# A change to a kernel

A Trainium2 kernel in raw Bass for eight cores. Each change is traced through the code before it is run; then its result is given, and at the end why.

## The inputs

From the reference program:

~~~python
kernel_name = 'mk_sandwich_d1_jaxref_1024_8fa582'
~~~

The reference program's inputs, by name, type and shape, before any split over the cores:

~~~text
L0_attn_x: float32 [8, 4096, 1024]
L0_ffn_slot_init: float32 [64, 1024]
L0_ffn_w1: float32 [2048, 512]
L0_ffn_b1: float32 [512]
L0_ffn_w2: float32 [512, 64]
L0_ffn_b2: float32 [64]
L0_ffn_tau: float32 [1]
L0_ffn_Wih: float32 [3072, 1024]
L0_ffn_Whh: float32 [3072, 1024]
L0_ffn_bih: float32 [3072]
L0_ffn_bhh: float32 [3072]
L0_ffn_wq: float32 [1024, 256]
L0_ffn_bq: float32 [256]
L0_ffn_wk: float32 [1024, 256]
L0_ffn_bk: float32 [256]
L0_ffn_wv: float32 [1024, 1024]
L0_ffn_bv: float32 [1024]
L0_ffn_ln_g: float32 [1024]
L0_ffn_ln_b: float32 [1024]
L0_ffn_wvp: float32 [1024, 1024]
L0_ffn_bvp: float32 [1024]
L0_ffn_wo: float32 [1024, 1024]
L0_ffn_bo: float32 [1024]
~~~

## The kernel

This version passes the check below. Parts that the changes do not touch are left out, as marked.

~~~python
import numpy as np
import ml_dtypes
import concourse.bass as bass
import concourse.mybir as mybir
from concourse.bass_utils import run_bass_kernel_spmd
from contextlib import ExitStack
F32 = mybir.dt.float32
BF16 = mybir.dt.bfloat16
AF = mybir.ActivationFunctionType
OP = mybir.AluOpType
AX = mybir.AxisListType.X
P = 128
NT = 32
NP = NT // 2
D = 1024
H = 512
NS = 64
DQ = 256
EPS = 1e-5
ROOT_EPS = EPS ** 0.5
NCORES = 8
NX1 = 5
GROUPS = (0, 1, 2, 3, 4, 6, 8, 10, 12, 16, 20, 24, 28, NT)
NX3 = 8
GC = 4
NW = 3
NSP = 4
NMID = 3
NCHUNK = 52
NG = NCHUNK // GC
ROWS = ("bhr", "bhz", "bhn", "bir", "biz", "bin", "bv", "g", "b", "bo")
NROW = 2 * len(ROWS) + 1
SELECT = {"r": ("bhr", "bir"), "z": ("bhz", "biz"), "hn": ("bhn",), "in": ("bin",), "bv": ("bv",),
          "g": ("g",), "b": ("b",), "bo0": 0, "bo1": 1, "b2": 2}
NSEL = len(SELECT)
def _build():
    nc = bass.Bass("TRN2", target_bir_lowering=False, dynamic_dma_scratch_size=4096)
    def din(name, shp, dt=F32):
        return nc.dram_tensor(name, shp, dt, kind="ExternalInput").ap()
    x_d = din("x", [NP, P, 2 * D])
    out_d = nc.dram_tensor("out", [NT * P, D], F32, kind="ExternalOutput").ap()
    w1a_d = din("w1a", [2, P, 2 * D])
    w1b_d = din("w1b", [2, P, 2 * D])
    w2_d = din("w2", [P, 4 * NS])
    b1_d = din("b1", [P, 4])
    tau_d = din("tau", [1])
    st_d = din("slotT", [P, 8 * NS])
    spk_d = din("slotP", [P, H])
    whh_d = din("whh", [3, 2, 2, P, 2 * D])
    wmid_d = din("wmid", [NG, 2, P, 2 * D])
    x2_d = nc.dram_tensor("x2", [NSP, P, 2 * D], F32, kind="Internal").ap()
    rows_d = din("rows", [NROW, H])
    bqk_d = din("bqk", [P, 12])
    cmat_d = din("c_mat", [P, 4 * P], BF16)
    ce2_d = din("c_e2", [P, NT])
    cps_d = din("c_ps", [P, P])
    csel_d = din("c_sel", [NS, NSEL * P], BF16)
    out_r = out_d.rearrange("(j p) c -> p j c", p=P)
    def row(ap, n, parts):
        return ap.rearrange("(o j) -> o j", o=1).broadcast_to((parts, n))
    es = ExitStack()
    with es:
        sbt = lambda name, shp, dt=F32: es.enter_context(nc.sbuf_tensor(name, shp, dt))
        sem = lambda name: es.enter_context(nc.semaphore(name))
        sb_x = sbt("sb_x", [P, NT * D])
        cmat = sbt("cmat", [P, 4 * P], BF16)
        c_e2 = sbt("ce2", [P, NT])
        alpha = sbt("alpha", [P, NT * NS], BF16)
        gh = sbt("gh", [P, 3 * H])
        sT = sbt("sT", [P, 8 * NS], BF16)
        w2 = sbt("w2_s", [P, 4 * NS], BF16)
        mv = sbt("mv", [P, NT * 2])
        nm = sbt("nm", [P, NT])
        r1 = sbt("r1", [P, NT])
        sq = sbt("sqs", [P, NT])
        s2 = sq
        vr = sbt("vr", [P, NT])
        r3 = vr
        half = sbt("half", [P, 4])
        nb = sbt("nb", [P, NT])
        tmp = sbt("tmp", [P, 8])
        smT = sbt("smT", [P, 8], BF16)
        smf = sbt("smf", [P, 8])
        b1c = sbt("b1c", [P, 4])
        hbias = sbt("hbias", [P, 4])
        brow = sbt("brow", [NS, H], BF16)
        csel = sbt("csel", [NS, NSEL * P], BF16)
        tau = sbt("tau_s", [P, 1])
        itau = sbt("itau", [P, 1])
        dnr = mv[:, 0:1]
        bn6 = sbt("bn6", [P, 24])
        bqk = sbt("bqk_s", [P, 12])
        wsl = sbt("wsl", [P, NW * GC * D], BF16)
        x1b = sbt("x1b", [P, NX1 * D], BF16)
        tri, upr, one, eye = (cmat[:, k * P:(k + 1) * P] for k in range(4))
        R0 = es.enter_context(nc.psum_tensor("R0", [P, D], F32))
        R1 = es.enter_context(nc.psum_tensor("R1", [P, D], F32))
        R2 = es.enter_context(nc.psum_tensor("R2", [P, D], F32))
        R3 = es.enter_context(nc.psum_tensor("R3", [P, D], F32))
        RR = [R0, R1, R2, R3]
        SI = R2[:, 0:H]
        XB = R2[:, H:D].bitcast(BF16)
        BA = R3[:, 0:H]
        BB = R3[:, H:D]
        SPARE = R0[:, H:D]
        DN = R1[:, 0:1]
        ea = ExitStack()
        sba = lambda name, shp, dt=F32: ea.enter_context(nc.sbuf_tensor(name, shp, dt))
        w1a = sba("w1a_s", [P, 8 * H], BF16)
        junk = sba("junk", [P, 2 * D], BF16)
        xT = sba("xT", [P, 2 * 8 * 2 * P], BF16)
        htb = sba("htb", [P, 4 * 2 * P], BF16)
        x3b = sba("x3b_s", [P, NX3 * D], BF16)
        db = sba("db", [P, 4 * NS])
        eb = db
        m8 = sba("m8", [P, 16])
        zb = sba("zb", [P, 4])
        rz = sba("rz", [P, 4])
        ea.close()
        w1b = x3b[:, 4 * D:4 * D + 8 * H]
        rowf = alpha[0:NS, 16 * NS:32 * NS].bitcast(F32)
        rowh = alpha[32:64, 8 * NS:16 * NS]
        xtail = sb_x[:, 24 * D:32 * D].bitcast(BF16)
        whh_at = (xtail[:, 0:8 * D], xtail[:, 8 * D:16 * D], wsl[:])
        em = ExitStack()
        sbm = lambda name, shp, dt=F32: em.enter_context(nc.sbuf_tensor(name, shp, dt))
        msl = sbm("msl", [P, NMID * GC * D], BF16)
        spk = x1b[:, 4 * D:5 * D].bitcast(F32)
        c_ps = sbm("cps", [P, P])
        aT = sbm("aT", [P, NP * P], BF16)
        siT = sbm("siT", [P, H], BF16)
        svd = sbm("svd", [P, D], BF16)
        snb = svd[:, 0:H]
        snT = svd[:, H:D]
        vb = siT
        svT = x1b[:, 4 * D:5 * D]
        svf = wsl[:, 8 * D:10 * D].bitcast(F32)
        qd = sbm("qd", [P, 2 * P], BF16)
        kTs = sbm("kTs", [P, 2 * NS], BF16)
        ebd = sbm("ebd", [P, P], BF16)
        ebT = sbm("ebT", [P, P], BF16)
        sm = sbm("smx", [P, 16])
        st3 = sbm("st3", [P, 4])
        em.close()
        pr = gh[:, 0:H]
        pz = gh[:, H:D]
        hn = gh[:, D:D + H]
        yv = pr
        def xs(j):
            return sb_x[:, j * D:(j + 1) * D]
        def x1s(j):
            return x1b[:, (j % NX1) * D:(j % NX1 + 1) * D]
        def x3s(j):
            return x3b[:, (j % NX3) * D:(j % NX3 + 1) * D]
        def pair(p):
            return sb_x[:, 2 * p * D:2 * (p + 1) * D]
        def slot(g):
            if NW <= g < NW + NSP:
                return pair(g - NW).bitcast(BF16)
            ten, k = ((wsl, g) if g < NW else (x1b, 0) if g == 7 else (msl, g - 8) if g < 11 else (wsl, g - 11))
            return ten[:, k * GC * D:(k + 1) * GC * D]
        def wch(c):
            return slot(c // GC)[:, (c % GC) * D:(c % GC + 1) * D]
        xTv = xT[:].rearrange("p (u c t k) -> p u c t k", u=2, t=2, k=P)
        s_xin = {a: sem(f"xin{a}") for a in (0, 1, *range(2, NT, 2))}
        s_wm = [sem(f"wm{g}") for g in range(NG)]
        s_whh = [[sem(f"whh{g}{u}") for u in range(2)] for g in range(3)]
        s_spill = [sem(f"spill{p}") for p in range(NSP)]
        s_back = [sem(f"back{p}") for p in range(NSP)]
        s_rows = [sem(f"rows{k}") for k in range(2)]
        (s_st, s_w1a, s_w1b, s_w2, s_cmat, s_e2, s_tau, s_b1, s_sel, s_bqk, s_spk, s_ps, s_out) = (
            sem(f"d_{n}") for n in ("st", "w1a", "w1b", "w2", "cmat", "e2", "tau", "b1", "sel", "bqk",
                                    "spk", "ps", "out"))
        s_set, s_r1, s_s2, s_r3, s_x3 = (sem(n) for n in ("set", "r1", "s2", "r3", "x3"))
        s_x1 = [sem("x1even"), sem("x1odd")]
        s_bn, s_agg, s_var, s_nb, s_x2, s_xT = (sem(n) for n in ("bn", "agg", "var", "nb", "x2", "xT"))
        s_top, s_low, s_dist, s_wgt, s_al = (sem(n) for n in ("top", "low", "dist", "wgt", "al"))
        s_smT, s_bhi, s_brow, s_itau, s_hbias = (sem(n) for n in ("smT", "bhi", "brow", "itau", "hbias"))
        s_cum, s_tr, s_hA, s_hB, s_lg, s_si, s_gate, s_c0 = (
            sem(n) for n in ("cum", "tr", "hA", "hB", "lg", "si", "gate", "c0"))
        s_sqc, s_sqx, s_gA, s_gB, s_exp, s_gh = (
            sem(n) for n in ("sqc", "sqx", "gA", "gB", "exp", "gh"))
        (s_dn, s_siT0, s_pr, s_pz, s_pn, s_alT, s_snT0, s_qk, s_sc, s_pv, s_ebT0, s_sco, s_gb, s_psm, s_yT0, s_pvp, s_po) = (sem("m_" + n) for n in ("dn", "siT0", "pr", "pz", "pn", "alT", "snT0", "qk", "sc", "pv", "ebT0", "sco",
                                          "gb", "psm", "yT0", "pvp", "po"))
        (s_siT, s_ebd0, s_gates, s_snT, s_qk1, s_soft, s_norm, s_yT, s_svT, s_mean, s_svd0) = (
            sem("m_" + n) for n in ("siT", "ebd0", "gates", "snT", "qk1", "soft", "norm", "yT", "svT", "mean", "svd0"))
        (s_tr_r, s_tr_z, s_tr_n, s_aT, s_eb, s_vb, s_msq, s_svf, s_svd1, s_yrs) = (
            sem("m_" + n) for n in ("tanh_r", "tanh_z", "tanh_n", "aT", "eb", "vb", "msq", "svf", "svd1",
                                    "yrs"))
        s_tp, s_tq, s_tv, s_ts, s_tf = (sem("t_" + n) for n in ("prod", "sqr", "var", "scale", "sum"))
        def group(j):
            return max(k for k, a in enumerate(GROUPS) if a <= j)
        def xin(j):
            return s_xin[j if j < 2 else j - j % 2]
        NQ = NT // 4
        LOAD_AT = {2: (2,), 4: (0, 1, 3), 5: (4, 5, 6), 7: (7,)}
        GATE_AT = {4: 0, 6: 1, 8: 2}
        turns = list(range(2 * NSP, NT)) + list(range(2 * NSP))
        def a_bank(i):
            return {NP - 3: R0[:, 0:H], NP - 2: R0[:, H:D], NP - 1: R1[:, H:D]}.get(i, BA)
        def b_bank(i):
            return R1[:, 0:H] if i == NP - 2 else BB
        def LG(i):
            return R0[:, 0:2 * NS] if i == NP - 1 else BA[:, 0:2 * NS]
        def by4(ap):
            return ap.rearrange("p (t s) -> p t s", s=NS)
        def sp_program(s):
            def load_x(a, n):
                o = a % 2 * D
                s.dma_start(out=sb_x[:, a * D:(a + n) * D], in_=x_d[a // 2, :, o:o + n * D]).then_inc(s_xin[a], 16)
            load_x(0, 1)
            load_x(1, 1)
            load_x(2, 2)
            load_x(4, 2)
            load_x(6, 2)
            s.wait_ge(s_w1a, 16)
            for a in range(8, 24, 2):
                load_x(a, 2)
            def spill(p):
                s.wait_ge(s_x2, 2 * p + 2)
                s.dma_start(out=x2_d[p], in_=pair(p)).then_inc(s_spill[p], 16)
            for g in range(2):
                s.wait_ge(s_gate, g + 1)
                load_x(24 + 4 * g, 2)
                load_x(26 + 4 * g, 2)
            for p in range(NSP):
                spill(p)
            s.dma_start(out=bqk[:], in_=bqk_d).then_inc(s_bqk, 16)
            s.wait_ge(s_cum, NT)
            s.dma_start(out=spk, in_=spk_d).then_inc(s_spk, 16)
            s.wait_ge(s_al, NP // 2)
            s.wait_ge(s_si, NT)
            s.wait_ge(s_sqx, NT)
            s.dma_start(out=c_ps[:], in_=cps_d).then_inc(s_ps, 16)
            for p in range(NSP):
                s.wait_ge(s_spill[p], 16)
                if p == 0:
                    s.wait_ge(s_pz, 2)
                elif p < 3:
                    s.wait_ge(s_pn, p)
                else:
                    s.wait_ge(s_qk, 1)
                s.wait_ge(s_wm[12], 16)
                s.dma_start(out=pair(p), in_=x2_d[p]).then_inc(s_back[p], 16)
            for u, j in enumerate(turns):
                s.wait_ge(s_tf, u + 1)
                s.dma_start(out=out_r[:, j, :], in_=xs(j)).then_inc(s_out, 16)
            s.wait_ge(s_out, 16 * NT)
        def pool_program(g):
            def load(name_sem, out, in_):
                g.dma_start(out=out, in_=in_).then_inc(name_sem, 16)
            def load_group(name_sem, out, in_):
                load(name_sem, out.rearrange("p (k c) -> p k c", c=2 * D), in_.rearrange("k p c -> p k c"))
            def load_whh(n):
                for u in range(2):
                    load_group(s_whh[n][u], whh_at[n][:, u * GC * D:(u + 1) * GC * D], whh_d[n, u])
            def stats_pow(k):
                a, b = GROUPS[k], GROUPS[k + 1]
                g.wait_ge(s_var, k + 1)
                g.tensor_tensor(r1[:, a:b], r1[:, a:b], half[:, 0:b - a], op=OP.pow).then_inc(s_r1, 1)
            def make_x1(j):
                if not 0 <= j < NT:
                    return
                if j in GROUPS:
                    g.wait_ge(s_r1, group(j) + 1)
                if j >= NX1:
                    g.wait_ge(s_cum, j - NX1 + 3)
                g.tensor_scalar(x1s(j), xs(j), nm[:, j:j + 1], r1[:, j:j + 1],
                                op0=OP.add, op1=OP.mult).then_inc(s_x1[j % 2], 1)
            def scale2(j):
                if not 0 <= j < NT:
                    return
                g.wait_ge(s_sqc, j + 1)
                g.tensor_tensor(s2[:, j:j + 1], s2[:, j:j + 1], half[:, 0:1], op=OP.pow).then_inc(s_s2, 1)
            def root3(j):
                if not 0 <= j < NT:
                    return
                g.wait_ge(s_sqx, j + 1)
                g.tensor_tensor(r3[:, j:j + 1], r3[:, j:j + 1], half[:, 0:1], op=OP.pow).then_inc(s_r3, 1)
            def make_x3(j):
                if not 0 <= j < NT:
                    return
                g.wait_ge(s_r3, j + 1)
                if j == 4:
                    g.wait_ge(s_c0, 1)
                if j >= NX3:
                    g.wait_ge(s_si, j - NX3 + 1)
                g.tensor_scalar(x3s(j), xs(j), nm[:, j:j + 1], r3[:, j:j + 1],
                                op0=OP.add, op1=OP.mult).then_inc(s_x3, 1)
            load(s_st, sT[:], st_d)
            g.memset(rowf, 0.0).then_inc(s_set, 1)
            g.memset(half[:], -0.5).then_inc(s_set, 1)
            g.memset(brow[:], 0.0).then_inc(s_set, 1)
            g.wait_ge(s_xin[0], 16)
            load_group(s_w1a, w1a[:], w1a_d)
            load_group(s_w1b, w1b, w1b_d)
            load(s_w2, w2[:], w2_d)
            g.wait_ge(s_set, 3)
            stats_pow(0)
            make_x1(0)
            stats_pow(1)
            make_x1(1)
            scale2(0)
            stats_pow(2)
            make_x1(2)
            scale2(1)
            stats_pow(3)
            make_x1(3)
            root3(0)
            make_x3(0)
            root3(1)
            scale2(2)
            stats_pow(4)
            make_x1(4)
            scale2(3)
            make_x3(1)
            make_x1(5)
            root3(2)
            make_x3(2)
            scale2(4)
            root3(3)
            load_whh(0)
            stats_pow(5)
            scale2(5)
            make_x1(6)
            root3(4)
            make_x1(7)
            make_x3(3)
            scale2(6)
            stats_pow(6)
            make_x3(4)
            make_x1(8)
            scale2(7)
            root3(5)
            make_x3(5)
            stats_pow(7)
            scale2(8)
            load_whh(1)
            root3(6)
            make_x1(9)
            make_x1(10)
            make_x3(6)
            root3(7)
            make_x3(7)
            scale2(9)
            scale2(10)
            make_x1(11)
            root3(8)
            stats_pow(8)
            make_x1(12)
            make_x3(8)
            make_x1(13)
            make_x1(14)
            scale2(11)
            root3(9)
            for q in range(1, NQ):
                for n in LOAD_AT.get(q, ()):
                    p = n - NW
                    if n == 7:
                        g.wait_ge(s_cum, NT)
                    elif p >= 0:
                        g.wait_ge(s_spill[p], 16)
                        g.wait_ge(s_sqx, 2 * p + 2)
                        g.wait_ge(s_x3, 2 * p + 2)
                    elif n < 2:
                        g.wait_ge(s_gate, 3)
                    load_group(s_wm[n], slot(n), wmid_d[n])
                root3(4 * q + 6)
                scale2(4 * q + 8)
                make_x3(4 * q + 5)
                make_x1(4 * q + 11)
                make_x3(4 * q + 6)
                if 4 * q + 12 < NT:
                    stats_pow(group(4 * q + 12))
                root3(4 * q + 7)
                scale2(4 * q + 9)
                make_x3(4 * q + 7)
                scale2(4 * q + 10)
                make_x1(4 * q + 12)
                make_x1(4 * q + 13)
                root3(4 * q + 8)
                make_x3(4 * q + 8)
                if q == 1:
                    load_whh(2)
                scale2(4 * q + 11)
                make_x1(4 * q + 14)
                root3(4 * q + 9)
            g.wait_ge(s_hA, NP)
            load_group(s_wm[8], slot(8), wmid_d[8])
            g.wait_ge(s_lg, NP)
            load_group(s_wm[9], slot(9), wmid_d[9])
            g.wait_ge(s_si, NT)
            load_group(s_wm[10], slot(10), wmid_d[10])
            for n in (11, 12):
                g.wait_ge(s_pr, n - 10)
                load_group(s_wm[n], slot(n), wmid_d[n])
            g.wait_ge(s_norm, 6)
            g.tensor_tensor(sm[:, 10:11], sm[:, 9:10], half[:, 0:1], op=OP.pow).then_inc(s_yrs, 1)
            for u, j in enumerate(turns):
                g.wait_ge(s_tq, u + 1)
                g.tensor_scalar(s2[:, j:j + 1], sq[:, j:j + 1], EPS, 1.0, op0=OP.add, op1=OP.mult).then_inc(s_tv, 1)
                g.wait_ge(s_tv, u + 1)
                g.tensor_tensor(s2[:, j:j + 1], s2[:, j:j + 1], half[:, 0:1], op=OP.pow).then_inc(s_ts, 1)
        def dve_program(v):
            def halves(j):
                if not 0 <= j < NT:
                    return
                b = bn6[:, (j % 2) * 12:(j % 2) * 12 + 12]
                v.wait_ge(xin(j), 16)
                v.bn_stats(b[:, 0:6], sb_x[:, j * D:j * D + H])
                v.bn_stats(b[:, 6:12], sb_x[:, j * D + H:(j + 1) * D]).then_inc(s_bn, 1)
            def moments(j):
                if not 0 <= j < NT:
                    return
                v.wait_ge(s_bn, j + 1)
                v.bn_aggr(mv[:, 2 * j:2 * j + 2], bn6[:, (j % 2) * 12:(j % 2) * 12 + 12]).then_inc(s_agg, 1)
            def scales(k):
                a, b = GROUPS[k], GROUPS[k + 1]
                mvp = mv[:, 2 * a:2 * b].rearrange("p (t k) -> p t k", k=2)
                v.wait_ge(s_agg, b)
                v.tensor_scalar(r1[:, a:b], mvp[:, :, 1], EPS, None, op0=OP.add)
                v.tensor_scalar(nm[:, a:b], mvp[:, :, 0], -1.0, None, op0=OP.mult).then_inc(s_var, 1)
                v.tensor_scalar(nb[:, a:b], mvp[:, :, 0], -1.0 / 32.0, ROOT_EPS / 32.0,
                                op0=OP.mult, op1=OP.add).then_inc(s_nb, 1)
            def make_x2(j):
                if not 0 <= j < NT:
                    return
                v.wait_ge(s_s2, j + 1)
                v.scalar_tensor_tensor(xs(j), RR[j % 2][:], s2[:, j:j + 1], xs(j),
                                       op0=OP.mult, op1=OP.add).then_inc(s_x2, 1)
            def evac_t(j):
                if not 0 <= j < NT:
                    return
                v.wait_ge(s_tr, j + 1)
                v.tensor_copy(xTv[:, j // 2 % 2, :, j % 2, :],
                              XB.rearrange("p (c k) -> p c k", k=P)).then_inc(s_xT, 1)
            def top8(i):
                if not 0 <= i < NP:
                    return
                v.wait_ge(s_lg, i + 1)
                if i == NP - 1:
                    v.wait_ge(s_dist, 2 * i)
                for t2 in range(2):
                    v.max(out=m8[:, 8 * t2:8 * t2 + 8], in_=LG(i)[:, t2 * NS:(t2 + 1) * NS]).then_inc(s_top, 1)
            def lower(i):
                if not 0 <= i < NP:
                    return
                for t2 in range(2):
                    o = (2 * (i % 2) + t2) * NS
                    v.wait_ge(s_top, 2 * i + t2 + 1)
                    v.tensor_scalar(db[:, o:o + NS], LG(i)[:, t2 * NS:(t2 + 1) * NS],
                                    m8[:, 8 * t2 + 7:8 * t2 + 8], -1e30, op0=OP.is_lt, op1=OP.mult).then_inc(s_low, 1)
            def distance(i):
                if not 0 <= i < NP:
                    return
                for t2 in range(2):
                    o = (2 * (i % 2) + t2) * NS
                    v.wait_ge(s_low, 2 * i + t2 + 1)
                    v.scalar_tensor_tensor(db[:, o:o + NS], LG(i)[:, t2 * NS:(t2 + 1) * NS],
                                           m8[:, 8 * t2:8 * t2 + 1], db[:, o:o + NS],
                                           op0=OP.subtract, op1=OP.add).then_inc(s_dist, 1)
            def weigh_sum(i):
                if 0 <= i < NP and i % 2:
                    v.wait_ge(s_exp, i // 2 + 1)
                    v.tensor_reduce(zb[:], by4(eb[:]), axis=AX, op=OP.add).then_inc(s_wgt, 1)
            def weigh_over(i):
                if 0 <= i < NP and i % 2:
                    v.wait_ge(s_wgt, 2 * (i // 2) + 1)
                    v.reciprocal(rz[:], zb[:]).then_inc(s_wgt, 1)
            def weigh(i):
                if 0 <= i < NP and i % 2:
                    k = i // 2
                    v.wait_ge(s_wgt, 2 * k + 2)
                    v.tensor_tensor(by4(alpha[:, 4 * k * NS:4 * (k + 1) * NS]), by4(eb[:]),
                                    rz[:].unsqueeze(2).broadcast_to((P, 4, NS)), op=OP.mult).then_inc(s_al, 1)
            def slot_mean():
                v.wait_ge(s_st, 16)
                v.tensor_reduce(smf[:], by4(sT[:]), axis=AX, op=OP.add).then_inc(s_smT, 1)
                v.wait_ge(s_smT, 1)
                v.tensor_scalar(smT[:], smf[:], 1.0 / NS, None, op0=OP.mult).then_inc(s_smT, 1)
            def bias_rows():
                v.wait_ge(s_set, 3)
                v.wait_ge(s_rows[0], 16)
                v.wait_ge(s_rows[1], 16)
                v.tensor_copy(brow[0:32, :], rowf[0:32, :]).then_inc(s_brow, 1)
                v.tensor_copy(rowh, rowf[32:64, :]).then_inc(s_bhi, 1)
                v.wait_ge(s_bhi, 1)
                v.tensor_tensor(brow[32:64, :], rowf[32:64, :], rowh, op=OP.subtract).then_inc(s_brow, 1)
            def tau_row():
                v.wait_ge(s_tau, 16)
                v.tensor_reduce(tmp[:, 0:1], tau[:], axis=AX, op=OP.max,
                                apply_absolute_value=True).then_inc(s_itau, 1)
                v.wait_ge(s_itau, 1)
                v.tensor_scalar(tmp[:, 1:2], tmp[:, 0:1], 0.1, None, op0=OP.add).then_inc(s_itau, 1)
                v.wait_ge(s_itau, 2)
                v.reciprocal(itau[:], tmp[:, 1:2]).then_inc(s_itau, 1)
            def hidden_bias():
                v.wait_ge(s_c0, 1)
                v.wait_ge(s_b1, 16)
                v.tensor_tensor(hbias[:], SI[:, 0:4], b1c[:], op=OP.add).then_inc(s_hbias, 1)
            slot_mean()
            halves(0)
            moments(0)
            scales(0)
            halves(1)
            moments(1)
            scales(1)
            bias_rows()
            halves(2)
            moments(2)
            scales(2)
            halves(3)
            moments(3)
            make_x2(0)
            scales(3)
            make_x2(1)
            halves(4)
            halves(5)
            moments(4)
            moments(5)
            scales(4)
            make_x2(2)
            evac_t(0)
            halves(6)
            moments(6)
            make_x2(3)
            halves(7)
            evac_t(1)
            tau_row()
            moments(7)
            make_x2(4)
            scales(5)
            halves(8)
            evac_t(2)
            make_x2(5)
            halves(9)
            moments(8)
            hidden_bias()
            moments(9)
            scales(6)
            halves(10)
            halves(11)
            moments(10)
            evac_t(3)
            make_x2(6)
            moments(11)
            top8(0)
            scales(7)
            lower(0)
            evac_t(4)
            make_x2(7)
            distance(0)
            halves(12)
            evac_t(5)
            moments(12)
            make_x2(8)
            halves(13)
            moments(13)
            top8(1)
            halves(14)
            lower(1)
            halves(15)
            distance(1)
            moments(14)
            evac_t(6)
            weigh_sum(1)
            moments(15)
            make_x2(9)
            weigh_over(1)
            scales(8)
            halves(16)
            make_x2(10)
            for q in range(1, NQ - 2):
                weigh(2 * q - 1)
                moments(4 * q + 12)
                evac_t(4 * q + 3)
                halves(4 * q + 13)
                moments(4 * q + 13)
                top8(2 * q)
                halves(4 * q + 14)
                lower(2 * q)
                moments(4 * q + 14)
                distance(2 * q)
                make_x2(4 * q + 7)
                halves(4 * q + 15)
                evac_t(4 * q + 4)
                make_x2(4 * q + 8)
                moments(4 * q + 15)
                if 4 * q + 12 < NT:
                    scales(group(4 * q + 12))
                top8(2 * q + 1)
                evac_t(4 * q + 5)
                lower(2 * q + 1)
                distance(2 * q + 1)
                halves(4 * q + 16)
                evac_t(4 * q + 6)
# ... lines 597 to 627 left out
            v.wait_ge(s_siT, 2)
            v.wait_ge(s_si, NT)
            v.wait_ge(s_sqx, NT)
            v.tensor_scalar(snb, SI, dnr, None, op0=OP.mult).then_inc(s_siT, 1)
            def turned(dst):
                xv = XB[:, 0:4 * P].rearrange("p (k h s) -> p k h s", h=2, s=NS)
                return dst.rearrange("p (h k s) -> p k h s", h=2, k=4), xv
# ... lines 635 to 637 left out
            v.tensor_copy(*turned(siT[:])).then_inc(s_siT, 1)
            v.wait_ge(s_pr, 2)
            v.wait_ge(s_gh, 3)
            v.tensor_tensor(pr, BA, pr, op=OP.add).then_inc(s_gates, 1)
            v.wait_ge(s_tr_r, 1)
            v.scalar_tensor_tensor(hn, pr, 1.0, hn, op0=OP.add, op1=OP.mult).then_inc(s_gates, 1)
            v.wait_ge(s_pz, 2)
            v.tensor_tensor(pz, BB, pz, op=OP.add).then_inc(s_gates, 1)
            v.wait_ge(s_pn, 2)
            v.wait_ge(s_gates, 2)
            v.scalar_tensor_tensor(hn, hn, 0.5, R0[:, 0:H], op0=OP.mult, op1=OP.add).then_inc(s_gates, 1)
# ... lines 649 to 660 left out
            v.tensor_copy(*turned(snT)).then_inc(s_snT, 1)
            v.wait_ge(s_qk, 1)
            v.wait_ge(s_bqk, 16)
            for k in range(2):
# ... lines 665 to 710 left out
            v.wait_ge(s_mean, 1)
            v.tensor_scalar(svd[:, 0:H], svf[:, 0:H], sm[:, 13:14], None, op0=OP.add).then_inc(s_svd0, 1)
            for u, j in enumerate(turns):
                v.wait_ge(s_ts, u + 1)
                if j < 2 * NSP and j % 2 == 0:
                    v.wait_ge(s_back[j // 2], 16)
                v.scalar_tensor_tensor(xs(j), RR[u % 4][:], s2[:, j:j + 1], xs(j),
                                       op0=OP.mult, op1=OP.add).then_inc(s_tf, 1)
        def act_program(a):
            def load(name_sem, out, in_):
                a.dma_start(out=out, in_=in_).then_inc(name_sem, 16)
            def sq_c(j):
                if not 0 <= j < NT:
                    return
                if j == 0:
                    a.wait_ge(s_e2, 16)
                else:
                    a.wait_ge(s_sqc, j)
                a.wait_ge(s_cum, j + 1)
                a.activation(junk[:, 0:D], RR[j % 2][:], AF.Square, scale=1.0 / 32.0, bias=c_e2[:, j:j + 1],
                             accum_out=sq[:, j:j + 1]).then_inc(s_sqc, 1)
            def sq_x(j):
                if not 0 <= j < NT:
                    return
                a.wait_ge(s_x2, j + 1)
                if j in GROUPS:
                    a.wait_ge(s_nb, group(j) + 1)
                if j:
                    a.wait_ge(s_sqx, j)
                a.activation(junk[:, D:2 * D], xs(j), AF.Square, scale=1.0 / 32.0, bias=nb[:, j:j + 1],
                             accum_out=vr[:, j:j + 1]).then_inc(s_sqx, 1)
            def gelu(bank, jc):
                for q in range(2):
                    t = a.activation(htb[:, (jc + q) * 2 * P:(jc + q + 1) * 2 * P], bank[:, q * 2 * P:(q + 1) * 2 * P],
                                     AF.Gelu, bias=hbias[:, jc + q:jc + q + 1])
                return t
            def gelu_a(i):
                if 0 <= i < NP:
                    a.wait_ge(s_hA, i + 1)
                    if i == 0:
                        a.wait_ge(s_hbias, 1)
                    gelu(a_bank(i), 0).then_inc(s_gA, 1)
            def gelu_b(i):
                if 0 <= i < NP:
                    a.wait_ge(s_hB, i + 1)
                    if i == NP - 1:
                        a.wait_ge(s_lg, NP - 1)
                    gelu(b_bank(i), 2).then_inc(s_gB, 1)
            def exps(k):
                if k == 0:
                    a.wait_ge(s_itau, 3)
                a.wait_ge(s_dist, 4 * k + 4)
                a.activation(eb[:], db[:], AF.Exp, scale=itau[:]).then_inc(s_exp, 1)
            def keep_gate(g):
                a.wait_ge(s_gate, g + 1)
                a.activation(gh[:, g * H:(g + 1) * H], BB, AF.Identity).then_inc(s_gh, 1)
            a.preload_act_table(AF.Gelu)
            load(s_cmat, cmat[:], cmat_d)
# ... lines 769 to 847 left out
            def keep_alpha_t(q):
                a.wait_ge(s_alT, q + 1)
                a.activation(aT[:, 4 * q * P:4 * (q + 1) * P], SPARE.bitcast(BF16)[:, 0:4 * P],
                             AF.Identity).then_inc(s_aT, 1)
# ... lines 852 to 864 left out
            for h in range(2):
                a.wait_ge(s_po, h + 1)
                a.activation(svf[:, h * H:(h + 1) * H], R0[:, h * H:(h + 1) * H], AF.Identity,
                             accum_out=sm[:, 11 + h:12 + h]).then_inc(s_svf, 1)
            a.wait_ge(s_mean, 1)
            a.activation(svd[:, H:D], svf[:, H:D], AF.Identity, bias=sm[:, 13:14]).then_inc(s_svd1, 1)
            for u, j in enumerate(turns):
                a.wait_ge(s_tp, u + 1)
                if u:
# ... lines 874 to 876 left out
        def pe_program(e):
            def cumsum(j):
                if not 0 <= j < NT:
                    return
                R = RR[j % 2]
# ... lines 882 to 886 left out
                if j >= 1:
                    for h in range(2):
                        e.matmul(R[:, h * H:(h + 1) * H], one, x1s(j - 1)[:, h * H:(h + 1) * H],
                                 start=(j == 1), stop=False, skip_group_check=True)
                else:
                    e.wait_ge(s_cmat, 16)
                e.wait_ge(s_x1[j % 2], j // 2 + 1)
# ... lines 894 to 896 left out
            def trans(j):
                if not 0 <= j < NT:
                    return
                e.wait_ge(s_x3, j + 1)
                if j:
                    e.wait_ge(s_xT, j)
                for dc in range(8):
                    t = e.transpose(XB[:, dc * P:(dc + 1) * P], x3s(j)[:, dc * P:(dc + 1) * P], eye)
                t.then_inc(s_tr, 1)
            def hidden(i, bank, jcs):
                for q, jc in enumerate(jcs):
                    ob = bank[:, q * 2 * P:(q + 1) * 2 * P]
                    for dc in range(8):
                        t = e.matmul(ob, w1a[:, dc * H + jc * P:dc * H + (jc + 1) * P],
                                     xT[:, (8 * (i % 2) + dc) * 2 * P:(8 * (i % 2) + dc + 1) * 2 * P],
                                     start=(q == 0 and dc == 0), stop=(dc == 7), skip_group_check=True)
                return t
            def hidden_a(i):
# ... lines 915 to 917 left out
                if i == NP - 3:
                    e.wait_ge(s_x2, NT - 1)
                elif i > NP - 3:
                    e.wait_ge(s_x2, NT)
                elif i:
                    e.wait_ge(s_dist, 2 * i)
                else:
                    e.wait_ge(s_w1a, 16)
                hidden(i, a_bank(i), (0, 1)).then_inc(s_hA, 1)
            def hidden_b(i):
                if not 0 <= i < NP:
                    return
                e.wait_ge(s_xT, 2 * i + 2)
                if i in GATE_AT:
                    e.wait_ge(s_gh, GATE_AT[i] + 1)
                if i == NP - 2:
                    e.wait_ge(s_x2, NT)
                elif i == NP - 1:
                    e.wait_ge(s_gB, NP - 2)
                hidden(i, b_bank(i), (2, 3)).then_inc(s_hB, 1)
            def logits(i):
# ... lines 939 to 946 left out
                if NP - 3 <= i < NP - 1:
                    e.wait_ge(s_dist, 2 * i)
                k = list(SELECT).index("b2")
                e.matmul(LG(i)[:, 0:2 * NS], csel[:, k * P:(k + 1) * P], brow[:, 0:2 * NS], start=True, stop=False,
                         skip_group_check=True)
                for t2 in range(2):
                    for jc in range(4):
                        t = e.matmul(LG(i)[:, t2 * NS:(t2 + 1) * NS],
                                     htb[:, jc * 2 * P + t2 * P:jc * 2 * P + (t2 + 1) * P],
                                     w2[:, jc * NS:(jc + 1) * NS], start=False, stop=(jc == 3),
                                     skip_group_check=True)
                t.then_inc(s_lg, 1)
            def slot_in(j):
                if not 0 <= j < NT:
                    return
                if j % 4 == 0:
                    e.wait_ge(s_al, j // 4 + 1)
                for h in range(2):
                    t = e.matmul(SI[h * NS:(h + 1) * NS, :], alpha[:, j * NS:(j + 1) * NS],
                                 x3s(j)[:, h * H:(h + 1) * H], start=(j == 0), stop=(j == NT - 1),
                                 skip_group_check=True)
                t.then_inc(s_si, 1)
            def add_rows(out, what, first=True):
                k = list(SELECT).index(what)
                return e.matmul(out, csel[:, k * P:(k + 1) * P], brow[:], start=first, stop=False,
                                skip_group_check=True)
            def gate_h(g):
                add_rows(BB, ("r", "z", "hn")[g])
                for dc in range(8):
                    if dc % GC == 0:
                        e.wait_ge(s_whh[g][dc // GC], 16)
                    for h in range(2):
                        t = e.matmul(BB[h * NS:(h + 1) * NS, :], sT[:, dc * NS:(dc + 1) * NS],
                                     whh_at[g][:, dc * D + h * H:dc * D + (h + 1) * H], start=False, stop=(dc == 7),
                                     skip_group_check=True)
                t.then_inc(s_gate, 1)
            def const_sum():
                e.wait_ge(s_w1b, 16)
                e.wait_ge(s_smT, 2)
                for jc in range(4):
                    for dc in range(8):
                        t = e.matmul(SI[:, jc:jc + 1], w1b[:, dc * H + jc * P:dc * H + (jc + 1) * P], smT[:, dc:dc + 1],
                                     start=(jc == 0 and dc == 0), stop=(dc == 7), skip_group_check=True)
                t.then_inc(s_c0, 1)
            def busy(n, bank):
                for _ in range(n):
                    e.matmul(bank, one, cmat[:], start=True, stop=True, skip_group_check=True)
            def weight_sum(tiles):
                for j in tiles:
                    for h in range(2):
                        t = e.matmul(DN[h * NS:(h + 1) * NS, :], alpha[:, j * NS:(j + 1) * NS], one[:, 0:1],
                                     start=(j == 0), stop=(j == NT - 1), skip_group_check=True)
                t.then_inc(s_dn, 1)
# ... lines 1000 to 1076 left out
            def proj(bank, lhs, c0, done, a=0, b=8, first=False):
                for dc in range(a, b):
                    if dc % GC == 0:
                        e.wait_ge(s_wm[(c0 + dc) // GC], 16)
                    for h in range(2):
                        t = e.matmul(bank[h * NS:(h + 1) * NS, :], lhs[:, dc * NS:(dc + 1) * NS],
                                     wch(c0 + dc)[:, h * H:(h + 1) * H], start=(first and dc == 0),
                                     stop=(dc == 7), skip_group_check=True)
                    if dc % GC == GC - 1:
                        t.then_inc(done, 1)
            def alpha_t(q):
                if q:
                    e.wait_ge(s_aT, q)
                for k in range(4):
                    t = e.transpose(SPARE.bitcast(BF16)[:, k * P:(k + 1) * P],
                                    alpha[:, (4 * q + k) * P:(4 * q + k + 1) * P], eye)
                t.then_inc(s_alT, 1)
            def turn(src, done):
                for k in range(4):
                    t = e.transpose(XB[:, k * P:(k + 1) * P], src[:, k * P:(k + 1) * P], eye)
                t.then_inc(done, 1)
# ... lines 1098 to 1100 left out
            e.wait_ge(s_siT, 4)
            proj(BA, siT, 0, s_pr, first=True)
            proj(BB, siT, 8, s_pz, first=True)
            proj(R0[:, 0:H], siT, 16, s_pn)
            alpha_t(0)
            e.wait_ge(s_gates, 3)
# ... lines 1107 to 1111 left out
            e.wait_ge(s_snT, 1)
            e.wait_ge(s_wm[6], 16)
            for m in range(4):
                for dc in range(8):
                    o = (dc % 2) * H + m * P
                    t = e.matmul(R0[:, m * NS:(m + 1) * NS], wch(24 + dc // 2)[:, o:o + P],
                                 snT[:, dc * NS:(dc + 1) * NS], start=(m == 0 and dc == 0), stop=(dc == 7),
                                 skip_group_check=True)
            t.then_inc(s_qk, 1)
            alpha_t(2)
            proj(BA, snT, 28, s_pv, 0, GC)
# ... lines 1123 to 1151 left out
            busy(3, BB)
            e.wait_ge(s_wm[9], 16)
            e.wait_ge(s_wm[10], 16)
            e.wait_ge(s_yT, 1)
            for m in range(8):
# ... lines 1157 to 1163 left out
            for h in range(2):
                for dc in range(8):
                    if dc % GC == 0:
                        e.wait_ge(s_wm[(44 + dc) // GC], 16)
                        e.wait_ge(s_svT, dc // GC + 1)
                    t = e.matmul(R0[:, h * H:(h + 1) * H], svT[:, dc * P:(dc + 1) * P],
                                 wch(44 + dc)[:, h * H:(h + 1) * H], start=False, stop=(dc == 7),
                                 skip_group_check=True)
                t.then_inc(s_po, 1)
            e.wait_ge(s_svd0, 1)
            e.wait_ge(s_svd1, 1)
            for u, j in enumerate(turns):
                R = RR[u % 4]
# ... lines 1177 to 1185 left out
        def _(s):
            sp_program(s)
        @blk.gpsimd
        def _(g):
            pool_program(g)
        @blk.vector
        def _(v):
            dve_program(v)
        @blk.scalar
        def _(a):
            act_program(a)
        @blk.tensor
        def _(e):
            pe_program(e)
# ... lines 1200 to 1218 left out
def _chunks(w):
    return np.ascontiguousarray(w.reshape(8, P, w.shape[1]))
def kernel(**inputs):
# ... lines 1222 to 1238 left out
    shared = {
# ... lines 1240 to 1245 left out
        "rows": np.concatenate([f["bhh"], f["bih"]] + [f[k] for k in ("bv", "ln_g", "ln_b", "bo")]
                               + [np.tile(f["b2"], H // NS)]).reshape(NROW, H),
# ... lines 1248 to 1250 left out
    in_maps = [dict(shared, x=by_pair(x[c])) for c in range(NCORES)]
    res = run_bass_kernel_spmd(nc, in_maps, core_ids=list(range(NCORES)))
    return np.stack([r["out"] for r in res.results], axis=0)
~~~

## The check

Each version is built for the chip and then run in the instruction-level simulator with its race detector on. The run must end, and the outputs must be finite and agree with the reference within bounds. A version can fail by a data race, a semaphore race, a deadlock, NaN or inf, wrong values, a read of memory that it has not written, or a refusal by the build. The simulator fills memory that was never written with NaN and refuses most reads of bytes that still belong to an earlier tile.

## Change 1, to the kernel above

~~~diff
--- before.py
+++ after.py
@@ -24,7 +24,8 @@
 NX3 = 8
 GC = 4
 NW = 3
-NSP = 4
+NSP = 2
+GX = NW + NSP
 NMID = 3
 NCHUNK = 52
 NG = NCHUNK // GC
@@ -107,10 +108,10 @@
         ea = ExitStack()
         sba = lambda name, shp, dt=F32: ea.enter_context(nc.sbuf_tensor(name, shp, dt))
         w1a = sba("w1a_s", [P, 8 * H], BF16)
+        xT = sba("xT", [P, 2 * 8 * 2 * P], BF16)
+        x3b = sba("x3b_s", [P, NX3 * D], BF16)
         junk = sba("junk", [P, 2 * D], BF16)
-        xT = sba("xT", [P, 2 * 8 * 2 * P], BF16)
         htb = sba("htb", [P, 4 * 2 * P], BF16)
-        x3b = sba("x3b_s", [P, NX3 * D], BF16)
         db = sba("db", [P, 4 * NS])
         eb = db
         m8 = sba("m8", [P, 16])
@@ -155,9 +156,12 @@
         def pair(p):
             return sb_x[:, 2 * p * D:2 * (p + 1) * D]
         def slot(g):
-            if NW <= g < NW + NSP:
+            if NW <= g < GX:
                 return pair(g - NW).bitcast(BF16)
-            ten, k = ((wsl, g) if g < NW else (x1b, 0) if g == 7 else (msl, g - 8) if g < 11 else (wsl, g - 11))
+            if g == GX + 7:
+                return pair(0).bitcast(BF16)
+            ten, k = ((wsl, g) if g < NW else (x1b, 0) if g == GX else (msl, g - GX - 1) if g < GX + 4
+                      else (wsl, g - GX - 4))
             return ten[:, k * GC * D:(k + 1) * GC * D]
         def wch(c):
             return slot(c // GC)[:, (c % GC) * D:(c % GC + 1) * D]
@@ -193,9 +197,9 @@
         def xin(j):
             return s_xin[j if j < 2 else j - j % 2]
         NQ = NT // 4
-        LOAD_AT = {2: (2,), 4: (0, 1, 3), 5: (4, 5, 6), 7: (7,)}
+        LOAD_AT = {2: (2,), 4: (0, 1, 3), 5: (4,), 7: (GX,)}
         GATE_AT = {4: 0, 6: 1, 8: 2}
-        turns = list(range(2 * NSP, NT)) + list(range(2 * NSP))
+        turns = list(range(2 * NSP, NT)) + [2, 3, 0, 1]
         def a_bank(i):
             return {NP - 3: R0[:, 0:H], NP - 2: R0[:, H:D], NP - 1: R1[:, H:D]}.get(i, BA)
         def b_bank(i):
@@ -232,15 +236,12 @@
             s.wait_ge(s_si, NT)
             s.wait_ge(s_sqx, NT)
             s.dma_start(out=c_ps[:], in_=cps_d).then_inc(s_ps, 16)
-            for p in range(NSP):
+            for p in (1, 0):
                 s.wait_ge(s_spill[p], 16)
+                s.wait_ge(s_pn, 1)
+                s.wait_ge(s_wm[12], 16)
                 if p == 0:
-                    s.wait_ge(s_pz, 2)
-                elif p < 3:
-                    s.wait_ge(s_pn, p)
-                else:
-                    s.wait_ge(s_qk, 1)
-                s.wait_ge(s_wm[12], 16)
+                    s.wait_ge(s_po, 2)
                 s.dma_start(out=pair(p), in_=x2_d[p]).then_inc(s_back[p], 16)
             for u, j in enumerate(turns):
                 s.wait_ge(s_tf, u + 1)
@@ -356,7 +357,7 @@
             for q in range(1, NQ):
                 for n in LOAD_AT.get(q, ()):
                     p = n - NW
-                    if n == 7:
+                    if n == GX:
                         g.wait_ge(s_cum, NT)
                     elif p >= 0:
                         g.wait_ge(s_spill[p], 16)
@@ -386,14 +387,17 @@
                 make_x1(4 * q + 14)
                 root3(4 * q + 9)
             g.wait_ge(s_hA, NP)
-            load_group(s_wm[8], slot(8), wmid_d[8])
-            g.wait_ge(s_lg, NP)
-            load_group(s_wm[9], slot(9), wmid_d[9])
-            g.wait_ge(s_si, NT)
-            load_group(s_wm[10], slot(10), wmid_d[10])
-            for n in (11, 12):
-                g.wait_ge(s_pr, n - 10)
-                load_group(s_wm[n], slot(n), wmid_d[n])
+            load_group(s_wm[GX + 1], slot(GX + 1), wmid_d[GX + 1])
+            load_group(s_wm[GX + 2], slot(GX + 2), wmid_d[GX + 2])
+            g.wait_ge(s_si, NT - 4)
+            load_group(s_wm[GX + 3], slot(GX + 3), wmid_d[GX + 3])
+            for k in (1, 2):
+                g.wait_ge(s_pr, k)
+                load_group(s_wm[GX + 3 + k], slot(GX + 3 + k), wmid_d[GX + 3 + k])
+            g.wait_ge(s_pz, 1)
+            load_group(s_wm[GX + 6], slot(GX + 6), wmid_d[GX + 6])
+            g.wait_ge(s_pz, 2)
+            load_group(s_wm[GX + 7], slot(GX + 7), wmid_d[GX + 7])
             g.wait_ge(s_norm, 6)
             g.tensor_tensor(sm[:, 10:11], sm[:, 9:10], half[:, 0:1], op=OP.pow).then_inc(s_yrs, 1)
             for u, j in enumerate(turns):
~~~

### Trace

1. Hunks in order.
- Constants: `NSP` 4→2 and new `GX = NW + NSP` = 5. This resizes `x2_d`, `s_spill` and `s_back`.
- Arena `ea`: `xT` and `x3b` move ahead of `junk`; `htb` follows `junk`. The `em` arena lies over the same bytes.
- `slot(g)`: a new map, including `g == GX + 7` onto `pair(0)`.
- `LOAD_AT`: q=5 loads only 4, q=7 loads 5. `turns` becomes 4..31, then 2, 3, 0, 1.
- SP: reload order is pair 1, then pair 0, with waits on `s_pn`, `s_wm[12]` and `s_po`.
- Pool, in the q loop: the test for the `x1b` load is `n == GX`.
- Pool tail: loads 6, 7, 8, then 9, 10 behind `s_pr`, and 11, 12 behind `s_pz`.

2. The slot map with numbers. Groups 0,1,2 → `wsl` k=0,1,2; 3,4 → pairs 0,1; 5 → `x1b`; 6,7,8 → `msl` k=0,1,2; 9,10,11 → `wsl` k=0,1,2; 12 → pair 0. All 13 groups are covered. Each is loaded once: 2 at q=2, 0,1,3 at q=4, 4 at q=5, 5 at q=7, and 6..12 in the tail. No group stays unloaded.

3. Arena bytes, counted from the arena start. `w1a` 0–8192, `xT` 8192–16384, `x3b` 16384–32768, `junk` 32768–36864, `htb` 36864–38912, `db` after that. The total is unchanged, since the same tensors are only permuted. The `em` side: `msl` 0–24576, `c_ps` to 25088, `aT` to 29184, `siT` to 30208, `svd` to 32256, `qd` to 32768, `kTs` to 33024, `ebd` to 33280, `ebT` to 33536, then `sm` and `st3`.

4. Is group 7 early? It now waits only for `s_hA` = 16 and fills 8192–16384, exactly `xT`. The readers of `xT` are `hidden_a` and `hidden_b`. Group 6 fills `w1a` behind the same wait, and `hidden` reads `w1a` and `xT` in the same matmuls. So the question reduces to whether `hidden_b(15)` precedes `hidden_a(15)` on TensorE. That sequence lies in left-out lines. The earlier version loaded `w1a` behind the same wait, which is only evidence; this point stays open but adds nothing beyond the `w1a` case. The last `xT` write is covered by the `s_xT` wait of the hidden matmuls.

5. Is group 8 early? It fills 16384–24576, which is `x3b` tiles 0–3, last used by j=24..27. `g.wait_ge(s_si, NT - 4)` means `slot_in(0..27)` finished. The Trainium skill's TensorE page says that MATMULs complete in program order. The transposes of those tiles must precede the last hidden pair, because `s_xT` counts them and `s_hA` = 16 was already waited for. Closed.

6. The `em` tensors over `x3b` tiles 4–7 (`c_ps`, `aT`, `siT`, `svd`, `qd`): SP waits `s_si` = NT for `c_ps`, and DVE waits it before `snb`. `kTs`, `ebd`, `ebT` and `sm` now lie over the `sq_c` half of `junk`. `s_sqx` = 32 needs `s_x2` = 32, hence `s_s2` = 32, hence `s_sqc` = 32, so the junk writes are finished. A writer gated only by `s_si` is covered as well, since `s_si` = 32 needs `s_x3` = 32, then `s_r3`, then `s_sqx`. No conflict is visible.

7. Reuse in the tail.
- Group 9 over group 0 waits `s_pr` 1, after chunks 0–3.
- Group 10 over group 1 waits `s_pr` 2.
- Group 11 over group 2 waits `s_pz` 1, after chunks 8–11.
- Group 12 over group 3 in pair 0 waits `s_pz` 2, after chunks 12–15.
- Pair 1 is reloaded after `s_pn` 1, once chunks 16–19 are read. Pair 0 is reloaded after `s_po` 2 and `s_wm[12]`, once chunks 48–51 are read.
All these slots are free of their former weights.

8. Deadlock? Pool waits `s_pr`, then `s_pz`; TensorE's `pr` and `pz` need only groups 0–3, loaded earlier. `s_wm[6]` is loaded before those waits. SP stops at `s_po` 2 before any output DMA, but the projection raising `s_po` needs nothing from SP's later DMAs. DVE's waits on `s_back[1]` at j=2 and `s_back[0]` at j=0 come at u=28 and u=30, reachable after the earlier turns. No cycle in the printed lines.

9. The last turns: tiles 4–7 are never overwritten by weights now, so no spill is needed for them. `j < 2 * NSP and j % 2 == 0` catches j=2 and j=0; tiles 3 and 1 follow in the same DVE queue. The semaphore counts go by `u`. Closed.

10. Does anything else name bytes in `wsl` k=2, now occupied late by group 11? That slot is columns 8D–12D. The alias `svf = wsl[:, 8 * D:10 * D].bitcast(F32)` is untouched. It was harmless while this slot held only group 2, consumed by `pz`. Now `wch(44)` is `wsl` columns 8D–9D and `wch(45)` is 9D–10D. As float32, `svf[:, 0:H]` has 512 elements × 4 = 2048 bytes, exactly chunk 44; `svf[:, H:D]` is exactly chunk 45.

11. Run the output projection. TensorE, h=0: dc=0..7 read `wch(44 + dc)[:, 0:H]`, then `t.then_inc(s_po, 1)` gives 1. h=1, dc=0: it waits `s_wm[11]` and `s_svT` ≥ 1, both met already in h=0, then reads `wch(44)[:, H:D]`, columns 8D+512 to 9D. ACT, h=0: `a.wait_ge(s_po, h + 1)` passes at 1, and `a.activation(svf[:, h * H:(h + 1) * H], ...)` writes all of columns 8D–9D.

12. Does anything order that write after the h=1 read? The ACT wait covers only h=0. TensorE has no wait on `s_svf` between the two halves. The Trainium skill's overview says that engines run in parallel and synchronize only through semaphores, so TensorE's issue order does not bind ACT. The write and the h=1, dc=0 read touch the same bytes unordered. For h=1 the ACT write comes after `s_po` 2, so chunk 45 is safe.

13. PSUM at that point: ACT reads R0's first bank while TensorE writes `R0[:, H:D]`, the other bank. No collision is added there.

14. Weighing. Memory size, load coverage and wait cycles show no fault. The certain fault is the unordered pair on `wsl` columns 8D–9D: ACT's `svf` write for h=0 against TensorE's read of chunk 44 for h=1. It holds on every schedule, since no semaphore separates them. Wrong values would be a timing-dependent consequence, as float32 bytes read as bf16 weights. The forecast is a data race reported in the output projection.

Verdict before the run: it fails with a data race (chance of passing: 4 in 100).

### Result

The version failed with a data race.

~~~text
RaceCondition: Single-core race (core 0)
WRITE(wsl) without proper synchronization with prior op READ(wsl) which is PE instruction #1556, but this WRITE is only synchronized with PE instructions through #1555.
Prior Instruction I-3676 :  PE Matmult out=[dt.float32@R0_set+512:[[1024, 128], [1, 512]]] in=[dt.bfloat16@wsl_set+8704:[[12288, 128], [1, 512]], dt.bfloat16@x1b_set+4096:[[5120, 128], [1, 128]]] start_tensor_calc=False stop_tensor_calc=False tile_size=(128, 128) tile_position=(0, 0) 
Current Instruction I-1749 : ACT Activation out=[dt.float32@wsl_set+4096:[[6144, 128], [1, 512]], dt.float32@smx_set+11:[[16, 128], [1, 1]]] in=[dt.float32@R0_set:[[1024, 128], [1, 512]], 0, 1, 0] func=ActivationFunctionType.Identity  update:S[m_svf]++1
~~~

## Trying a fix

Steps 10 to 12 found this fault. PE #1556 reads `wsl` from 8704 = 8D + 512, chunk 44 for h=1. ACT I-1749 writes from float32 4096, which is column 8D, covered only through #1555. Its write needs `s_po` at 2.

~~~diff
--- before.py
+++ after.py
@@ -868,5 +868,5 @@
             a.activation(sm[:, 8:9], BA[:, 0:1], AF.Identity).then_inc(s_msq, 1)
             for h in range(2):
-                a.wait_ge(s_po, h + 1)
+                a.wait_ge(s_po, 2)
                 a.activation(svf[:, h * H:(h + 1) * H], R0[:, h * H:(h + 1) * H], AF.Identity,
                              accum_out=sm[:, 11 + h:12 + h]).then_inc(s_svf, 1)
~~~

`s_po` reaches 2 after the last h=1 matmul, so both `svf` writes follow every read of chunks 44 and 45. Between the halves TensorE waits only for weights and `svT`, so the stronger wait closes no cycle. The slot map and all counts stay. The remaining risk is a second fault in the final turns, where the reload of `pair(0)` and the new order of `turns` have not been reached; the printed waits there hold. Chance of passing: 90 in 100.

The patched version passed the check.

The passing run confirms that both `svf` writes are ordered after the projection's reads; it was not run on a chip. The patch cures the fault but adds more order than needed: the h=0 write touches only chunk 44, yet it now waits for all h=1 matmuls and gives up that overlap. An `svf` on bytes whose weights are already consumed, likely `wsl[:, 0:2 * D]`, would keep it; no run tested that.

## Why change 1 failed

An engine's wait covers only the reads that come before the increment it waits for. The Trainium skill's overview gives the ground: engines run in parallel and only semaphores order them. Before the change, group 11 sat in `wsl` k=0 and group 12 in k=1, columns 0 to 8D, disjoint from `svf`.

On a chip the hazard is real: if the ACT write lands first, the matmul takes fp32 bytes as bf16 weights. Whether the matmul usually gets ahead is not run.

The trace in hindsight. The forecast before the first run was right, and steps 10 to 12 decided it.

Step 4 rested on left-out lines for the order of `hidden_b(15)` and `hidden_a(15)`. The patched version keeps the early group 7 load, and its run reports no race there. The same run supports steps 5 to 9 under the simulator, the reload of `pair(0)` and the new `turns` included, and says nothing more about a chip.

To carry over. When a slot map moves a weight group into another buffer region, list every other name bound to those bytes. For each write through such a name that follows the group's load, check that it is ordered after the group's last read, including later passes of an outer loop that reads the same chunk again. For each use of such a name that comes before the load, check that the load is ordered after it.
